# A change to a kernel

A Trainium2 kernel in raw Bass. Each change is traced through the code before it is run; then its result is given, and at the end why.

## The inputs

From the reference program:

~~~python
kernel_name = 'mk_prb_d4_jaxref_r8_775e81'
~~~

The reference program's inputs, by name, type and shape:

~~~text
L0_attn_inputs: float32 [16, 256, 128]
L0_attn_W_in: float32 [128, 512]
L0_attn_K_conv: float32 [4, 1, 256]
L0_attn_b_conv: float32 [256]
L0_attn_W_x: float32 [128, 96]
L0_attn_W_dt: float32 [64, 256]
L0_attn_b_dt: float32 [256]
L0_attn_A_log: float32 [256, 16]
L0_attn_D: float32 [256]
L0_attn_W_out: float32 [256, 128]
L0_attn_b_out: float32 [128]
L0_ffn_norm_weight: float32 [128]
L0_ffn_router_weight: float32 [16, 128]
L0_ffn_router_bias: float32 [16]
L0_ffn_fc1_weight: float32 [12, 512, 128]
L0_ffn_fc1_bias: float32 [12, 512]
L0_ffn_fc2_weight: float32 [12, 128, 512]
L0_ffn_fc2_bias: float32 [12, 128]
L0_ffn_constant_vectors: float32 [2, 128]
L1_attn_Wq: float32 [128, 128]
L1_attn_bq: float32 [128]
L1_attn_Wk: float32 [128, 128]
L1_attn_bk: float32 [128]
L1_attn_Wv: float32 [128, 128]
L1_attn_bv: float32 [128]
L1_attn_Wo: float32 [128, 128]
L1_attn_bo: float32 [128]
L1_ffn_w1: float32 [8, 352, 128]
L1_ffn_w2: float32 [8, 128, 352]
L1_ffn_w3: float32 [8, 352, 128]
L1_ffn_new_w1: float32 [1, 352, 128]
L1_ffn_new_w2: float32 [1, 128, 352]
L1_ffn_new_w3: float32 [1, 352, 128]
L1_ffn_gate_weight: float32 [8, 128]
L1_ffn_new_gate_weight: float32 [1, 128]
L1_ffn_gate_bias: float32 [1]
L2_attn_w_qkv: float32 [128, 384]
L2_attn_b_qkv: float32 [384]
L2_attn_a_q: float32 [8, 16]
L2_attn_b_q: float32 [16, 8]
L2_attn_a_v: float32 [8, 16]
L2_attn_b_v: float32 [16, 8]
L2_attn_w_proj: float32 [128, 128]
L2_attn_b_proj: float32 [128]
L2_ffn_ln_g: float32 [128]
L2_ffn_ln_b: float32 [128]
L2_ffn_attn_w: float32 [128, 128]
L2_ffn_attn_b: float32 [128]
L2_ffn_gate_w: float32 [128, 8]
L2_ffn_w1: float32 [8, 128, 512]
L2_ffn_b1: float32 [8, 512]
L2_ffn_w2: float32 [8, 512, 128]
L2_ffn_b2: float32 [8, 128]
L2_ffn_next_w: float32 [128, 128]
L2_ffn_next_b: float32 [128]
L3_attn_ln_g: float32 [128]
L3_attn_ln_b: float32 [128]
L3_attn_W_in: float32 [128, 640]
L3_attn_b_in: float32 [640]
L3_attn_W_out: float32 [256, 128]
L3_attn_b_out: float32 [128]
L3_attn_gamma_q: float32 [128]
L3_attn_beta_q: float32 [128]
L3_attn_gamma_k: float32 [128]
L3_attn_beta_k: float32 [128]
L3_ffn_wg: float32 [128, 8]
L3_ffn_w1: float32 [8, 128, 512]
L3_ffn_b1: float32 [8, 512]
L3_ffn_w2: float32 [8, 512, 128]
L3_ffn_b2: float32 [8, 128]
~~~

## The kernel

This version passes the check below. Parts that the changes do not touch are left out, as marked.

~~~python
from collections import namedtuple
from contextlib import ExitStack, contextmanager
import concourse.bass as bass
from concourse import mybir
F32 = mybir.dt.float32
BF16 = mybir.dt.bfloat16
I32 = mybir.dt.int32
ALU = mybir.AluOpType
ACT = mybir.ActivationFunctionType
AX_X = mybir.AxisListType.X
P = 128
D = 128
BATCH, T = 16, 256
N = BATCH * T
NT = N // P
QT = T // P
HEADS = 16
# ... lines 18 to 23 left out
DI, DS, DTR, TAPS = 256, 16, 64, 4
# ... lines 25 to 49 left out
def section(nc, title, *names):
    sems = [nc.alloc_semaphore(f"{title}_{n}") for n in names]
    with ExitStack() as ctx:
        def sb(name, shape, dt=F32):
            return ctx.enter_context(nc.sbuf_tensor(f"{title}_{name}", shape, dt))
# ... lines 55 to 59 left out
def setup(nc, g, t, x_in):
    with section(nc, "setup", "filled", "consts") as s, nc.Block() as block:
        @block.sync
        def _(sp):
# ... lines 64 to 68 left out
        def _(pool):
            for b, v in ((g.ident, 0.0), (g.ident_b, 0.0), (g.neg_b, 0.0), (g.ones_b, 1.0), (g.before, 0.0),
                         (g.ones_row, 1.0), (g.zeros, 0.0)):
                nc.gpsimd.memset(b[:], v).then_inc(s.filled, 1)
            nc.gpsimd.memset(g.blank[:], 0.0).then_inc(s.filled, 1)
            nc.gpsimd.memset(g.xn_row[:, :, D:ROW], 0.0).then_inc(s.filled, 1)
            pool.wait_ge(s.filled, 9)
# ... lines 76 to 87 left out
def normalise(nc, g, title, src, dst, dst_t, scale_col=None, bias_col=None, pool_job=None,
# ... lines 89 to 93 left out
    with section(nc, title, "cols_in", "stats_done", "aggr_done", "var_ready", "std_ready", "rstd_step", "xn_ready",
                 "turned", "t_ready", "job_done", "router_in", "router_scaled", "zeroed", "logits_done", "row_in", "r2_step",
                 "r2_sqrt", "xr_ready", "centre_set", "centred", "w_ready", *ROUTE, *MIX) as s:
        W = s.sb("router", [P, max(n_exp, 1)])
# ... lines 98 to 101 left out
        std = s.sb("std", [P, NT])
        rstd = g.rstd
        inv = s.sb("inv", [P, NT])
# ... lines 105 to 113 left out
        job = beside(s, s.sb) if beside else None
# ... lines 115 to 117 left out
        with nc.Block() as block:
            @block.sync
            def _(sp):
# ... lines 121 to 125 left out
                if router is not None:
                    sp.dma_start(W[:], router).then_inc(s.router_in, 16)
# ... lines 128 to 154 left out
            def _(pool):
# ... lines 156 to 160 left out
            def _(dve):
# ... lines 162 to 183 left out
                if router_scale is not None:
                    dve.wait_ge(s.router_in, 32)
                    nc.vector.tensor_scalar(W[:], W[:], wc[:, 0:1], None, ALU.mult).then_inc(s.router_scaled, 1)
# ... lines 187 to 203 left out
            def _(pe):
# ... lines 205 to 249 left out
            def _(act):
                def roots():
                    act.wait_ge(s.var_ready, 1)
                    nc.scalar.activation(std[:], rstd[:], ACT.Sqrt).then_inc(s.std_ready, 1)
# ... lines 254 to 264 left out
                for b in range(NT // G):
                    if raw and b == 2:
                        act.wait_ge(s.centred, 1)
                        nc.scalar.copy(W[:], g.ps[:, LB - 1, 0:n_exp]).then_inc(s.w_ready, 1)
# ... lines 269 to 303 left out
def mamba_front(nc, g, t, u, gate_d, delta, bc_d, r, disp, ybuf, scattered, f):
    SHIFTS = ((1, 0), (0, -1), (2, 1), (3, 2))
    AT_COUNT, AT_SIGMOID = 3, 3
    CH = 512
    NCH = N // CH
    W = 2 * DS
    FROM, BESIDE = 6, 5
    GROUP, LAG = 8, 8
    with section(nc, "front", *ROUTE, "xz_ready", "gate_ready", "gate_out0", "gate_out1", "act_done", "biased",
# ... lines 313 to 324 left out
        with ExitStack() as early:
            job = routing(nc, g, s, lambda name, shape, dt=F32: early.enter_context(
                nc.sbuf_tensor(f"route0_{name}", shape, dt)), t, "route0", E0, 2, CAP0, FIRST_MLP0, r, banks=(4, 5),
# ... lines 328 to 340 left out
        with nc.Block() as block:
            @block.sync
            def _(sp):
# ... lines 344 to 362 left out
                for p in range(2):
                    sp.wait_ge(gate_out[p], BATCH // 2 * 16)
                    sp.wait_ge(bc_out[p], NCH // 2 * 16)
                sp.wait_ge(s.rows_set, 32)
            @block.gpsimd
            def _(pool):
# ... lines 369 to 387 left out
            def _(pe):
# ... lines 389 to 438 left out
            def _(act):
# ... lines 440 to 482 left out
            def _(dve):
                def take(ch):
# ... lines 485 to 489 left out
                    nc.vector.tensor_copy(bc[:, ch % 2], g.ps[0:W, bc_bank(ch), :]).then_inc(s.bc_done, 1)
# ... lines 491 to 536 left out
def mamba_scan(nc, g, t, u, gate_d, delta, bc_d, disp, ybuf, r, scattered, f):
# ... lines 538 to 543 left out
    RING, HELD, AHEAD, HELD_X = 3, 4, 3, 4
    NE, CT = E0 - FIRST_MLP0, CAP0 // P
    W2, B1, B2, WN = FC * P, 2 * FC * P, 2 * FC * P + FC, 2 * FC * P + FC + D
    FIRST, SPACING = NT - SCATTERED_IN_FRONT + 3, 7
# ... lines 548 to 551 left out
    NGRP = NT // GRP
# ... lines 553 to 558 left out
    with section(nc, "scan", *names, "skip_made", "zeroed", "du_ready", "bu_made",
# ... lines 560 to 579 left out
        rows_in, stored = s.sems[:NGRP], (s.stored0, s.stored1)
# ... lines 581 to 600 left out
        with nc.Block() as block:
            @block.sync
            def _(sp):
# ... lines 604 to 626 left out
                def load_tokens(e):
                    if e >= HELD_X:
                        sp.wait_ge(stored[e % 2], ((e - HELD_X) // 2 + 1) * CT * 16)
# ... lines 630 to 644 left out
                for q in range(NQ):
# ... lines 646 to 658 left out
                    if q == Q_LOAD:
                        for p in range(2):
                            sp.wait_ge(stored[p], NE // 2 * CT * 16)
# ... lines 662 to 669 left out
            def _(pool):
# ... lines 671 to 674 left out
                def give_back(e, i):
# ... lines 676 to 678 left out
                    pool.indirect_dma_start(ybuf, bass.IndirectOffsetOnAxis(ap=place, axis=0), eyo[:, e % 2, i, :], None,
                                            bounds_check=ybuf.shape[0] - 1, oob_is_err=False).then_inc(stored[e % 2], 16)
# ... lines 681 to 706 left out
            def _(pe):
# ... lines 708 to 808 left out
            def _(act):
# ... lines 810 to 874 left out
            def _(dve):
# ... lines 876 to 882 left out
                def product(q):
                    dve.wait_ge(s.scan_done, q + 1)
                    dve.wait_ge(c_in[q % HELD], (q // HELD + 1) * 16)
                    if q >= RING:
                        dve.wait_ge(s.sum_done, (q - RING + 1) * DC)
# ... lines 888 to 895 left out
                def take_result(e):
                    dve.wait_ge(s.y_ready, e + 1)
                    if e >= 2:
                        dve.wait_ge(stored[e % 2], e // 2 * CT * 16)
# ... lines 900 to 911 left out
SCATTERED_IN_FRONT = 28
# ... lines 913 to 923 left out
def scatter_choice(nc, pool, done, disp, g, r, n):
    k, i = divmod(n, NT)
    pool.indirect_dma_start(disp, bass.IndirectOffsetOnAxis(ap=r.scat_i[:, k, i:i + 1], axis=0), g.xn_row[:, i, :], None,
                            bounds_check=disp.shape[0] - 1, oob_is_err=False).then_inc(done, 16)
def routing(nc, g, s, sb, t, title, n_exp, top, cap, first, r, banks=(1, 2), scale=None):
# ... lines 929 to 963 left out
    def sync(sp):
        if title == "route1":
            sp.dma_start(bias[:], t["f1_gate_b"].to_broadcast([P, E])).then_inc(s.r_in, 16)
    def tensor(pe):
        pe.wait_ge(s.r_chosen, 1)
        ch = chosen[:].rearrange("p t e -> p (t e)")
        nc.tensor.matmul(g.ps[:, POS, 0:NT * E], g.before[:], ch, start=True, stop=True)
        nc.tensor.matmul(g.ps[:, TOT, 0:NT * E], g.ones_b[:], ch, start=True, stop=True).then_inc(s.r_pos, 1)
# ... lines 972 to 979 left out
    def vector(dve):
        vector_choice(dve)
        vector_place(dve)
# ... lines 983 to 1108 left out
    job = Names()
    job.sync, job.tensor, job.scalar, job.vector, job.gpsimd = sync, tensor, scalar, vector, gpsimd
    job.vector_choice, job.vector_place = vector_choice, vector_place
    return job
def route_and_mix(nc, g, s, sb, t, r, k, in_done, m_out, later_loads):
    job = routing(nc, g, s, sb, t, "route1", E1, 2, None, 0, r, scale=g.rstd[:])
    mix = lora_mix(nc, g, s, sb, k, in_done, m_out)
    def tensor(pe):
        job.tensor(pe)
        mix.tensor(pe)
    def vector(dve):
        job.vector_choice(dve)
        mix.first(dve)
        job.vector_place(dve)
        mix.last(dve)
# ... lines 1124 to 1127 left out
def grouped(nc, g, s, sb, disp, ybuf, r, w13, w2):
# ... lines 1129 to 1137 left out
    stored = (s.stored0, s.stored1)
# ... lines 1139 to 1144 left out
    def sync(sp):
        for j in range(AHEAD1, NJ):
            sp.wait_ge(stored[j % 2], ((j - AHEAD1) // 2 + 1) * 16)
            load_tokens(sp, j)
# ... lines 1149 to 1213 left out
    def vector(dve):
        def take(j):
            if j >= NJ:
                return
            dve.wait_ge(s.turned, j + 1)
            nc.vector.tensor_copy(xt[:, j % 2, :], g.ps[:, 4 * (j % 2), 0:P]).then_inc(s.xt_ready, 1)
        def gated(j):
            if j >= NJ:
                return
            p = j % 2
            dve.wait_ge(s.a_ready, j + 1)
            dve.wait_ge(s.ab_ready, j + 1)
            if j >= 2:
                dve.wait_ge(s.y_ready, j - 1)
            nc.vector.tensor_tensor(rows(h[:, p]), g.ps[:, 4 * p + 2, 0:NH * P], rows(a[:, p]), ALU.mult).then_inc(s.h_ready, 1)
        def give(j):
            if j < 0:
                return
            p = j % 2
            dve.wait_ge(s.y_ready, j + 1)
            if j >= 2:
                dve.wait_ge(stored[p], j // 2 * 16)
            nc.vector.tensor_scalar(yo[:, p, :], g.ps[:, 4 * p + 3, 0:D], xin[:, j % AHEAD1, WEIGHT:WEIGHT + 1], None,
                                    ALU.mult).then_inc(s.y_out, 1)
        take(0)
        take(1)
        gated(0)
        for j in range(NJ):
            give(j - 1)
            take(j + 2)
            gated(j + 1)
        give(NJ - 1)
    def gpsimd(pool):
        nc.gpsimd.memset(wc[:, :, :, H1:H1_WIDE], 0.0).then_inc(s.pads_set, 1)
        for j in range(NJ):
            pool.wait_ge(s.y_out, j + 1)
            pool.indirect_dma_start(ybuf, bass.IndirectOffsetOnAxis(ap=xin[:, j % AHEAD1, ID:ID + 1].bitcast(I32), axis=0),
                                    yo[:, j % 2, :], None, bounds_check=2 * N - 1,
                                    oob_is_err=False).then_inc(stored[j % 2], 16)
        for p in range(2):
            pool.wait_ge(stored[p], len(range(p, NJ, 2)) * 16)
    job = Names()
    job.sync, job.tensor, job.scalar, job.vector, job.gpsimd = sync, tensor, scalar, vector, gpsimd
    job.first_tokens = first_tokens
    return job
def layer1(nc, g, t, m_out):
    with ExitStack() as c:
# ... lines 1261 to 1264 left out
        r.tile_e = c.enter_context(nc.sbuf_tensor("tile_e", [1, TILES1], I32))
# ... lines 1266 to 1269 left out
        m = c.enter_context(section(nc, "moe1", "scattered", "weights_in"))
        r.scattered, r.weights_in = m.scattered, m.weights_in
        w13 = c.enter_context(nc.sbuf_tensor("grouped_w13", [P, E1, 2 * H1], F32))
        w2 = c.enter_context(nc.sbuf_tensor("grouped_w2", [P, E1, len(H1_CUTS) * D], F32))
# ... lines 1274 to 1276 left out
        def prologue(loads, fill):
            with section(nc, "mixes", "mix_in0", "mix_in1") as mixes:
# ... lines 1279 to 1285 left out
                normalise(nc, g, "norm1", g.x, g.xn, g.xn_t, router=t["f1_gate"], n_exp=E1, disp=disp, prefetch=prefetch,
                          pool_job=pool_job, raw=True, table=ACT.Sigmoid,
                          beside=lambda s, sb: route_and_mix(nc, g, s, sb, t, r, k, mixes.sems, m_out, weights))
# ... lines 1289 to 1291 left out
def layer3(nc, g, t, out):
    with ExitStack() as c:
        r = Names()
        r.rows_i = c.enter_context(nc.sbuf_tensor("rows3", [P, 1, NT], I32))
        r.scat_i = c.enter_context(nc.sbuf_tensor("places3", [P, 1, NT], I32))
        r.w = c.enter_context(nc.sbuf_tensor("w3", [P, 1, NT], F32))
        disp = nc.dram_tensor("disp3", (E3 * CAP3, ROW), F32, kind="Internal").ap()
        ybuf = nc.dram_tensor("ybuf3", (N, D), F32, kind="Internal").ap()
        r.r2 = c.enter_context(nc.sbuf_tensor("factor3", [P, NT], F32))
        r.row = None
        gated_and_experts(nc, g, t, out, disp, ybuf, r)
def gated_and_experts(nc, g, t, out, disp, ybuf, r):
# ... lines 1304 to 1309 left out
    FIRST = 31
    HELD = 3
    GRP = 4
    NGRP = NT // GRP
    RESULTS = FIRST + NC + 5
    S_BANK, U_BANK, Z_BANK, V_BANK, O_BANK, TY_BANK, H_BANK = 0, 1, 2, 3, 4, 5, 6
    names = [f"gathered{j}" for j in range(NGRP)]
    with section(nc, "gau", *ROUTE, *names, "w_in", "xs_ready", "turned", "xt_ready",
# ... lines 1318 to 1331 left out
        ex_in, ew_in, stored = (s.ex_in0, s.ex_in1, s.ex_in2), (s.ew_in0, s.ew_in1), (s.stored0, s.stored1)
# ... lines 1333 to 1343 left out
        job = routing(nc, g, s, s.sb, t, "route3", E3, 1, CAP3, 0, r, banks=(H_BANK, TY_BANK), scale=g.rstd[:])
        r2 = r.r2
# ... lines 1346 to 1370 left out
        with nc.Block() as block:
            @block.sync
            def _(sp):
# ... lines 1374 to 1376 left out
                def load_tokens(e):
                    if e >= HELD:
                        for p in range(2):
                            sp.wait_ge(stored[p], landed(p, e - HELD + 1))
# ... lines 1381 to 1390 left out
                for p in range(2):
                    sp.wait_ge(stored[p], landed(p, E3))
# ... lines 1393 to 1404 left out
            def _(pool):
# ... lines 1406 to 1411 left out
                for i in range(NT):
                    pool.indirect_dma_start(disp, bass.IndirectOffsetOnAxis(ap=r.scat_i[:, 0, i:i + 1], axis=0),
                                            g.xn_row[:, i, :], None, bounds_check=disp.shape[0] - 1,
# ... lines 1415 to 1417 left out
                for c in range(NC):
                    lo, n = CUTS[c % 2]
                    pool.wait_ge(s.y_out, c + 1)
                    for i in range(n):
                        place = exin[:, c // 2 % HELD, lo + i, ID:ID + 1].bitcast(I32)
                        pool.indirect_dma_start(ybuf, bass.IndirectOffsetOnAxis(ap=place, axis=0), eyo[:, c % 2, i, :],
                                                None, bounds_check=N - 1, oob_is_err=False).then_inc(stored[c % 2], 16)
            @block.tensor
            def _(pe):
# ... lines 1427 to 1534 left out
                for step in range(STEPS):
                    b, j = divmod(step, 4)
                    c = step - FIRST
# ... lines 1538 to 1554 left out
            def _(act):
                def scaled_rows(b):
# ... lines 1557 to 1560 left out
                    for i in range(QT):
                        tile = b * QT + i
                        ins = nc.scalar.activation(xs[:, b % 4, i, :], g.xn[:, tile, :], ACT.Copy,
                                                   scale=r2[:, tile:tile + 1])
# ... lines 1565 to 1616 left out
                for step in range(STEPS):
                    b, j = divmod(step, 4)
                    c = step - FIRST
# ... lines 1620 to 1630 left out
            def _(dve):
# ... lines 1632 to 1683 left out
                def take_result(c):
# ... lines 1685 to 1688 left out
                    if c >= 2:
                        dve.wait_ge(stored[c % 2], landed(c % 2, c // 2))
# ... lines 1691 to 1703 left out
                for step in range(STEPS):
                    b, j = divmod(step, 4)
                    c = step - FIRST
# ... lines 1707 to 1718 left out
                    for n in combined_at(step):
                        combine(n)
                for n in range(NGRP):
                    if combine_step(n) >= STEPS:
# ... lines 1723 to 1754 stand in the diff
            if ch >= BANKS:
                pe.wait_ge((s.p_low_q, s.p_low_k)[m], ch - BANKS + 1)
            nc.tensor.matmul(bank(ch, m), w[:, m, :], g.xn_t[:, ch * CH:(ch + 1) * CH], start=True,
                             stop=True).then_inc((s.p_yq, s.p_yk)[m], 1)
        def subtract_high(ch):
            if not 0 <= ch < NCH:
                return
            for m, high, left in ((0, s.p_high_q, s.p_rem_q), (1, s.p_high_k, s.p_rem_k)):
                pe.wait_ge(high, ch + 1)
                nc.tensor.matmul(bank(ch, m), g.neg_b[:], parts[:, ch % PB, HIGH[m]], start=False,
                                 stop=True, skip_group_check=True).then_inc(left, 1)
        def subtract_mid(ch):
            if not 0 <= ch < NCH:
                return
            for m, mid, left in ((0, s.p_mid_q, s.p_last_q), (1, s.p_mid_k, s.p_last_k)):
                pe.wait_ge(mid, ch + 1)
                nc.tensor.matmul(bank(ch, m), g.neg_b[:], parts[:, ch % PB, MID[m]], start=False,
                                 stop=True, skip_group_check=True).then_inc(left, 1)
        pe.wait_ge(s.p_w_in, 64)
# ... lines 1774 to 1786 stand in the diff
            dve.wait_ge(ready, ch + 1)
            if part is HIGH and ch >= PB:
                dve.wait_ge(stored[ch % PB], ch // PB * 32)
            nc.vector.tensor_scalar(parts[:, ch % PB, part[0]], bank(ch, 0), b[:, 0:1], None, ALU.add).then_inc(done, 1)
        dve.wait_ge(s.p_w_in, 64)
# ... lines 1792 to 1800 stand in the diff
                return
            act.wait_ge(ready, ch + 1)
            if part is HIGH and ch >= PB:
                act.wait_ge(stored[ch % PB], ch // PB * 32)
            nc.scalar.activation(parts[:, ch % PB, part[1]], bank(ch, 1), ACT.Identity, bias=b[:, 1:2]).then_inc(done, 1)
        act.wait_ge(s.p_w_in, 64)
        for ch in range(NCH + 2):
            take(ch - 2, s.p_last_k, LOW, s.p_low_k)
# ... lines 1809 to 1815 stand in the diff
              ybuf=None, r=None, dense=None):
    PAIRS = HEADS // 2
    NP = BATCH * PAIRS
    NG = HEADS // 4
    LEAD = 12
    RING = 4
    BUFS = 4
    KR, KM = 48, 50
    HR = P // 2
    W = 3 * P if causal else 2 * T
# ... lines 1826 to 1828 left out
    O_BANK = 6
    FILLS = BUFS + 3
    MID = (6 if moe else 4) * PAIRS
    GRP = 4
# ... lines 1833 to 1839 stand in the diff
                  "y_ready", "y_out", "stored0", "stored1", "combined"]
    if dense:
        names += ["fc_in", "fw_in0", "fw_in1", "f_r2", "f_sqrt", "f_xs", "f_turned", "f_x2", "f_att", "f_xa", "f_up", "f_act",
                  "f_y", "f_yt", "f_z", "f_zb", "f_zg", "f_added"]
    with section(nc, title, *names, *PROJECT, "w_in", "filled", "ones_set", "consts", "biased", "qk_in0", "qk_in1", "qk_in2", "qk_in3",
# ... lines 1845 to 1851 left out
        qs = s.sb("qs", [P, BUFS, PAIRS, T], BF16)
        ks = s.sb("ks", [P, BUFS, PAIRS, T], BF16)
        vx = s.sb("vx", [P, 2, QT, HEADS, P // 4])
        mb = s.sb("mb", [P, 2, PAIRS, 2 * (3 if causal else 2)])
# ... lines 1856 to 1860 left out
        mx_in = (s.mx_in0, s.mx_in1)
        gathered = s.sems[:NGRP]
        p_w = s.sb("p_w", [P, 2, D])
        p_b = s.sb("p_b", [P, 2])
        def weights(sp):
            for i in range(2):
                sp.dma_start(p_w[:, i, :], project[2 * i]).then_inc(s.p_w_in, 16)
                sp.dma_start(p_b[:, i:i + 1], project[2 * i + 1]).then_inc(s.p_w_in, 16)
            for dst, src in ((bo_s, bo), (wv_s, wv), (wo_s, wo), (bv_s, bv)):
                sp.dma_start(dst[:], src).then_inc(s.w_in, 16)
        def load_half(sp, b, half):
            tok, p, at = slice(b * T, (b + 1) * T), b % BUFS, half * HR
            for row, n in ((0, 3), (3, 2), (5, 1)):
                sp.dma_start(qs[at + row * HD:at + (row + n) * HD, p], q_parts[
# ... lines 1875 to 1883 stand in the diff
            nc.gpsimd.memset(mb[:], 0.0).then_inc(s.filled, 1)
            for p in range(2):
                nc.gpsimd.memset(vx[:, p], 0.0).then_inc(s.filled, 1)
# ... lines 1887 to 1901 left out
                        n_consts += 3
                pool.wait_ge(s.consts, n_consts)
            pool.wait_ge(s.filled, FILLS)
# ... lines 1905 to 1927 stand in the diff
            return 2 * i % 3
        steps = range(-LEAD, NP + PAIRS)
        def top(eng, b):
            eng.wait_ge(s.mt_ready, b + 1)
            for half in range(2):
                eng.dma_start(qs[half * HR + KR:half * HR + KM, b % BUFS],
                              mt[half * 2 * PAIRS:(half + 1) * 2 * PAIRS, b % 2, :]).then_inc(mx_in[b % 2], 16)
        with nc.Block() as block:
            @block.sync
            def _(sp):
                def load(b):
                    if b % 2 == 0:
# ... lines 1940 to 1951 stand in the diff
                        job.first_tokens(sp)
                    if b + BUFS < BATCH:
                        sp.wait_ge(s.s_ready, (b + 1) * PAIRS)
                        load(b + BUFS)
                    if (moe or dense) and (b + 1) * PAIRS == MID:
                        job.sync(sp)
            @block.gpsimd
            def _(pool):
# ... lines 1960 to 1984 left out
                if dense:
                    pool.wait_ge(s.w_in, 64)
                    pool.wait_ge(s.p_low_q, NCH)
# ... lines 1988 to 1993 stand in the diff
                        i, (k, tile) = n // 2, divmod(n, NT)
                        if n % 2 == 0:
                            if 1 <= i < NCH:
                                pool.wait_ge(s.p_low_q, i)
                            elif NCH <= i < NCH + LEAD // 3:
                                pool.wait_ge(s.m_taken, 3 * (i - NCH + 1))
                            elif i >= NCH + LEAD // 3:
                                pool.wait_ge(s.p_ready, 2 * (i - NCH - LEAD // 3) + 1)
                        if tile == 0:
                            mark(k)
                        if n == 2 * NCH:
                            pool.wait_ge(s.w_in, 64)
                        pool.indirect_dma_start(disp, bass.IndirectOffsetOnAxis(ap=r.scat_i[:, k, tile:tile + 1], axis=0),
                                                g.xn_row[:, tile, :], None, bounds_check=disp.shape[0] - 1,
                                                oob_is_err=False).then_inc(r.scattered, 16)
                        if 2 * NCH <= n < 2 * NCH + NT:
                            add_bias(n - 2 * NCH)
# ... lines 2011 to 2021 left out
            def _(pe):
                def maximum(i):
                    b, j = divmod(i, PAIRS)
                    p, step = b % BUFS, i - LEAD
                    if j == 0:
                        pe.wait_ge(qk_in[p], (b // BUFS + 1) * LOADS)
                    if step >= 1:
                        pe.wait_ge(s.p_ready, step)
                    elif 1 <= i < BESIDE:
                        pe.wait_ge(s.m_taken, i)
                    elif i >= 3 + BESIDE:
                        pe.wait_ge(s.m_taken, i - 2)
                    for q in range(QT):
                        lo, hi = ((0, P), (P, 3 * P))[q] if causal else (q * T, (q + 1) * T)
                        for half in range(2):
                            rows_of = slice(half * HR, half * HR + KR)
                            ins = nc.tensor.matmul(g.ps[:, 2 * m_slot(i) + half, lo:hi],
                                                   qs[rows_of, p, j, q * P:(q + 1) * P], ks[rows_of, p, j, 0:hi - lo],
                                                   start=True, stop=not causal)
                        if causal:
                            for h in range(2):
                                for half in range(2):
                                    rows_of = slice(half * HR, (half + 1) * HR)
                                    ins = nc.tensor.matmul(g.ps[:, 2 * m_slot(i) + half, hi - P + h * HR:hi],
                                                           half_eye[rows_of, h, :], ahead_k[rows_of, h, h * HR:P],
                                                           start=False, stop=h == 1)
                    ins.then_inc(s.m_ready, 1)
                def scores(i):
                    b, j = divmod(i, PAIRS)
                    p = b % BUFS
                    if j == 0:
                        pe.wait_ge(mx_in[b % 2], (b // 2 + 1) * 32)
                    if i + LEAD - 2 < NP:
                        pe.wait_ge(s.m_taken, i + LEAD - 1)
# ... lines 2056 to 2073 left out
                def values(gi, k):
                    b, jg = divmod(gi, NG)
# ... lines 2076 to 2082 left out
                    for r in range(4):
                        i, half = 2 * gi + r // 2, r % 2
                        ins = nc.tensor.matmul(g.ps[r * 32:(r + 1) * 32, O_BANK, q0:T],
                                               vx[:, b % 2, k, 4 * jg + r, :],
                                               pr[:, i % RING, half, k * T:k * T + T - q0],
# ... lines 2088 to 2090 left out
                def turn_outputs(b, q):
                    pe.wait_ge(s.o_taken, (b + 1) * NG)
# ... lines 2093 to 2098 left out
                    for gi in range(NG):
                        ins = nc.tensor.transpose(g.ps[:, MISC, gi * P:(gi + 1) * P],
                                                  ot[:, b % 2, gi, q * P:(q + 1) * P], g.ident[:])
                    ins.then_inc(s.ot_turned, 1)
                def turn_back(b):
                    pe.wait_ge(s.n_done, 2 * b + 2)
                    for q in range(QT):
                        ins = nc.tensor.transpose(g.ps[:, MISC, q * P:(q + 1) * P], on[:, q, :], g.ident[:])
                    ins.then_inc(s.back_turned, 1)
                def turn_maximum(b):
                    pe.wait_ge(s.nm_ready, b + 1)
                    if b >= 2:
                        pe.wait_ge(s.back_done, b - 1)
                    elif b == 1:
                        pe.wait_ge(s.vx_ready, 1)
                    for q in range(QT):
                        ins = nc.tensor.matmul(g.ps[0:4 * PAIRS, MISC, q * P:(q + 1) * P],
                                               m2[:, q].rearrange("p g a j -> p (g a j)"), g.ident_b[:],
                                               start=True, stop=True)
                    ins.then_inc(s.turned_nm, 1)
# ... lines 2119 to 2125 left out
                def project_out(b):
                    pe.wait_ge(s.back_done, b + 1)
                    pe.wait_ge(s.vx_ready, min(b + 3, BATCH))
                    for q in range(QT):
                        ins = nc.tensor.matmul(g.ps[:, MISC, q * D:(q + 1) * D], on_t[:, q * P:(q + 1) * P], wo_s[:],
                                               start=True, stop=True)
# ... lines 2132 to 2138 stand in the diff
                        pe.wait_ge(s.m_taken, MID + LEAD)
                        pe.wait_ge(s.p_ready, MID)
                        pe.wait_ge(s.o_taken, MID // 2 - 1)
                        pe.wait_ge(s.out_done, MID // PAIRS - 1)
# ... lines 2143 to 2150 stand in the diff
                        values(step // 2 - 1, step % 2)
                    if b >= 1 and j in (OT0, OT1):
                        turn_outputs(b - 1, j - OT0)
                    if b >= 1 and j == BACK:
                        turn_back(b - 1)
                    if 1 <= b + 1 < BATCH and j == TURN:
                        turn_maximum(b + 1)
# ... lines 2158 to 2162 left out
            def _(act):
                if dense:
                    job.root(act)
                parts.scalar(act)
                nc.scalar.preload_act_table(ACT.Exp)
                def exponent(i):
                    act.wait_ge(s.s_ready, i + 1)
                    if i >= RING:
                        act.wait_ge(s.pv_done, i // 2 - 1)
                    at = 2 * s_slot(i)
                    nc.scalar.activation(pr[:, i % RING], g.ps[:, at:at + 2, 0:W], ACT.Exp,
                                         scale=scale).then_inc(s.p_ready, 1)
                def take_outputs(gi):
                    act.wait_ge(s.pv_done, gi + 1)
                    nc.scalar.copy(ot[:, gi // NG % 2, gi % NG, :], g.ps[:, O_BANK, 0:T]).then_inc(s.o_taken, 1)
                for step in steps:
                    b, j = divmod(step, PAIRS)
                    if 4 <= step <= NP + 2 and step % 2 == 0:
                        take_outputs(step // 2 - 2)
# ... lines 2182 to 2187 stand in the diff
                        act.wait_ge(s.back_turned, b)
                        nc.scalar.copy(on_t[:], g.ps[:, MISC, 0:T]).then_inc(s.back_done, 1)
                    if 0 <= b + 1 < BATCH and j == TURN:
                        act.wait_ge(s.turned_nm, b + 2)
                        if b >= 1:
                            act.wait_ge(mx_in[(b + 1) % 2], (b - 1) // 2 * 32 + 32)
# ... lines 2194 to 2200 stand in the diff
                if dense:
                    job.variance(dve)
                dve.wait_ge(s.w_in, 64)
                def reduce(i):
                    b, j = divmod(i, PAIRS)
                    dve.wait_ge(s.m_ready, i + 1)
                    at = 2 * m_slot(i)
                    if causal:
                        v.tensor_reduce(mb[:, b % 2, j, :].rearrange("p (g n) -> p g n", g=2),
                                        g.ps[:, at:at + 2, 0:W].rearrange("p g (n k) -> p g n k", k=P),
                                        AX_X, ALU.max).then_inc(s.m_taken, 1)
                    else:
                        v.tensor_reduce(mb[:, b % 2, j, :],
                                        g.ps[:, at:at + 2, :].rearrange("p g (n k) -> p (g n) k", k=T),
                                        AX_X, ALU.max).then_inc(s.m_taken, 1)
                def split_maximum(b):
                    c = Chain(dve, s.m_step, b * (3 if causal else 1))
                    dve.wait_ge(s.m_taken, (b + 1) * PAIRS)
                    if b >= 1:
                        dve.wait_ge(s.turned_nm, b)
                    found = mb[:, b % 2].rearrange("p j (g n) -> p j g n", g=2)
                    if causal:
                        c.add(v.tensor_copy(m[:, :, :, 0], found[:, :, :, 0]))
                        c.step(v.tensor_tensor(m[:, :, :, 1], found[:, :, :, 1], found[:, :, :, 2], ALU.max))
                        found = m[:]
                    c.step(v.tensor_copy(m2[:, :, :, 0, :], found.rearrange("p j g n -> p n g j")))
                    v.tensor_tensor(m2[:, :, :, 1, :], found.rearrange("p j g n -> p n g j"), m2[:, :, :, 0, :],
                                    ALU.subtract).then_inc(s.nm_ready, 1)
                def normal(b, q):
                    dve.wait_ge(s.ot_turned, 2 * b + q + 1)
                    if b >= 1:
                        dve.wait_ge(s.back_turned, b)
                    o = g.ps[:, MISC, :].rearrange("p (h i) -> p h i", i=P // 4)
                    v.reciprocal(rc[:, q, :], o[:, :, HD]).then_inc(s.r_step, 1)
# ... lines 2235 to 2241 stand in the diff
                        job.factor(dve)
                    if (moe or dense) and step == MID:
                        dve.wait_ge(s.out_done, MID // PAIRS - 1)
                        job.vector(dve)
                    if BESIDE <= step + LEAD < NP:
                        reduce(step + LEAD)
                        if (step + LEAD) % PAIRS == PAIRS - 1:
                            split_maximum((step + LEAD) // PAIRS)
                    if b >= 1 and j in (OT0, OT1):
                        normal(b - 1, j - OT0)
                    if 0 <= b + 1 < BATCH and j == VALUES:
                        dve.wait_ge(s.v_ready, b + 2)
                        v.tensor_tensor(vx[:, (b + 1) % 2, :, :, 0:HD],
                                        g.ps[:, MISC, 0:QT * D].rearrange("p (k h d) -> p k h d", k=QT, h=HEADS),
                                        bv_s[:, None, :].to_broadcast([P, QT, D]).rearrange(
                                            "p k (h d) -> p k h d", h=HEADS), ALU.add).then_inc(s.vx_ready, 1)
                    if b >= 1 and j == OUT:
# ... lines 2259 to 2262 left out
                        if dense and step >= MID:
# ... lines 2264 to 2295 left out
    def tensor(pe):
        for i in range(2):
            pe.wait_ge(s.m_mixed, i + 1)
            nc.tensor.matmul(g.ps[:, weights[i], 0:P], w[:, i, :], mix[:, i, :], start=True, stop=True)
            if i == 0:
                ins = nc.tensor.matmul(g.ps[:, B_BANK, 0:1], mix[:, 0, :], bi[:, 0:1], start=True, stop=True)
            else:
                ins = nc.tensor.matmul(g.ps[:, B_BANK, P:2 * P], bi[:, 1:2].to_broadcast([P, P]), mix[:, 1, :],
                                       start=True, stop=True)
            ins.then_inc(s.m_both, 1)
# ... lines 2306 to 2317 left out
    job = Names()
    job.products, job.tensor, job.first, job.last = product, tensor, first, last
    return job
def attn2(nc, g, t, m):
    qp = nc.dram_tensor("q2_parts", (3, D, N), BF16, kind="Internal").ap()
    kp = nc.dram_tensor("k2_parts", (3, D, N), BF16, kind="Internal").ap()
    def prologue(loads, fill):
# ... lines 2325 to 2332 stand in the diff
    W2, B1, B2, WN = FC * P, 2 * FC * P, 2 * FC * P + FC, 2 * FC * P + FC + 1
    H_BANK, A_BANK, Y_BANK, T_BANK, Z_BANK = 0, 4, 5, 6, 7
    w = sb("fw", [P, 2, WN])
    ht = sb("ht", [P, FC, C])
    aw = sb("aw", [P, D])
    nw = sb("nw", [P, D])
    ab = sb("ab", [P, 1])
# ... lines 2340 to 2349 stand in the diff
    yt = sb("yt", [P, C])
    zb = sb("zb", [P, C])
    z = sb("z", [P, C])
# ... lines 2353 to 2365 left out
    def sync(sp):
        for e in range(2, E2):
            sp.wait_ge(s.f_yt, e - 1)
            load_weights(sp, e)
    def root(act):
        act.wait_ge(s.f_r2, 3)
        nc.scalar.activation(std[:], var[:], ACT.Sqrt).then_inc(s.f_sqrt, 1)
    def variance(dve):
        second_variance(nc, g, dve, s.f_r2, var)
    def factor(dve):
        second_root(nc, dve, s.f_r2, s.f_sqrt, var, std, inv, r2)
    def gpsimd(pool):
        pool.wait_ge(s.f_r2, 8)
        for e in range(E2):
            for i, tile in enumerate(tiles(e)):
                ins = nc.gpsimd.tensor_scalar(xs[:, e, i, :], g.xn[:, tile, :], r2[:, tile:tile + 1], None, ALU.mult)
# ... lines 2382 to 2473 left out
    def vector(dve):
        v = nc.vector
        def residual(e):
            if e >= E2:
                return
            dve.wait_ge(s.f_att, e + 1)
            if e >= 2:
                dve.wait_ge(s.f_up, (e - 1) * FC)
            v.scalar_tensor_tensor(out=xa[:, e % 2].rearrange("p (m t) -> p m t", m=MB),
                                   in0=g.ps[:, A_BANK, :].rearrange("p (m t) -> p m t", m=MB), scalar=ab[:, 0:1],
                                   in1=run_of(g.xn_t[:], e), op0=ALU.add, op1=ALU.add).then_inc(s.f_xa, 1)
        def result(e):
            dve.wait_ge(s.f_y, e + 1)
            if e >= 1:
                dve.wait_ge(s.f_z, e)
            v.tensor_scalar(yt[:], g.ps[:, Y_BANK, :], w[:, e % 2, B2:B2 + 1], None, ALU.add).then_inc(s.f_yt, 1)
        def following(e):
            if e < 0:
                return
            dve.wait_ge(s.f_z, e + 1)
            if e >= 1:
                dve.wait_ge(s.f_zg, e)
            v.tensor_tensor(zb[:].rearrange("p (k d) -> p k d", d=D),
                            g.ps[:, Z_BANK, :].rearrange("p (k d) -> p k d", d=D),
                            nb[:, None, :].to_broadcast([P, CT, D]), ALU.add).then_inc(s.f_zb, 1)
        def add(e):
            if e < 0:
                return
            dve.wait_ge(s.f_zg, e + 1)
            xs_e = g.x[:].rearrange("p (m t) d -> p m t d", m=MB)[:, :, 2 * e:2 * e + 2, :]
            v.tensor_tensor(xs_e, xs_e, z[:].rearrange("p (m t d) -> p m t d", m=MB, d=D),
                            ALU.add).then_inc(s.f_added, 1)
        residual(0)
        for e in range(E2):
            residual(e + 1)
            following(e - 1)
            result(e)
            add(e - 1)
        following(E2 - 1)
        add(E2 - 1)
    job = Names()
    job.weights, job.sync, job.gpsimd, job.tensor, job.scalar, job.vector = weights, sync, gpsimd, tensor, scalar, vector
    job.root, job.variance, job.factor = root, variance, factor
    return job
def layer0(nc, g, t, x_in):
    with ExitStack() as l:
# ... lines 2520 to 2524 left out
        m = l.enter_context(section(nc, "moe0", "scattered", "taps_in", "taps_scaled", "scan_in", "bias_in"))
        u = l.enter_context(nc.sbuf_tensor("u", [P, DC, N], F32))
        delta = l.enter_context(nc.sbuf_tensor("delta", [P, DC, N], F32))
        r = Names()
        r.const_w = l.enter_context(nc.sbuf_tensor("const_w0", [P, 2, NT], F32))
        r.scat_i = l.enter_context(nc.sbuf_tensor("places0", [P, 2, NT], I32))
        r.w = l.enter_context(nc.sbuf_tensor("w0", [P, 2, NT], F32))
        r.r2 = l.enter_context(nc.sbuf_tensor("factor0", [P, NT], F32))
        r.row = t["f0_norm"].to_broadcast([P, D])
        r.bias = l.enter_context(nc.sbuf_tensor("router_bias0", [P, E0], F32))
# ... lines 2535 to 2537 left out
        f.a_neg = l.enter_context(nc.sbuf_tensor("a_neg", [P, DC, DS], F32))
        f.d_col = l.enter_context(nc.sbuf_tensor("d_col", [P, DC], F32))
        f.near_last = l.enter_context(nc.sbuf_tensor("near_last", [P, NT - ADDED_IN_FRONT, D], F32))
        f.w_out = l.enter_context(nc.sbuf_tensor("w_out_m", [P, DC, D], F32))
        with ExitStack() as c:
            f.bc = c.enter_context(nc.sbuf_tensor("b_conv", [P, DC], F32))
            f.w = c.enter_context(nc.sbuf_tensor("w_in_sb", [P, 2 * DI], F32))
            f.wk = c.enter_context(nc.sbuf_tensor("w_taps", [P, TAPS, DI], F32))
# ... lines 2546 to 2560 left out
def program(nc, t, out):
    with ExitStack() as ctx:
        def sb(name, shape, dt=F32):
            return ctx.enter_context(nc.sbuf_tensor(name, shape, dt))
        g = Names()
        g.ps = ctx.enter_context(nc.psum_tensor("banks", [P, 8, 512], F32))
# ... lines 2567 to 2574 left out
        g.before = sb("before", [P, P], BF16)
# ... lines 2576 to 2582 left out
        with section(nc, "load", "x_in0", "x_in1", "x_in2", "x_in3") as s:
# ... lines 2584 to 2588 left out
def layouts(i):
# ... lines 2590 to 2607 left out
    def pack(w1, b1, w2, b2):
        w1, b1, w2, b2 = (np.asarray(a) for a in (w1, b1, w2, b2))
        e, _, f = w1.shape
# ... lines 2611 to 2627 left out
    by_d = np.arange(D).reshape(HEADS // 2, 2, HD).transpose(2, 1, 0).ravel()
# ... lines 2629 to 2639 left out
    for m, order in (("q", by_d), ("v", np.arange(D))):
        a, b = np.asarray(i["L2_attn_a_" + m]), np.asarray(i["L2_attn_b_" + m])
        rank = a.shape[1]
        big_a = np.zeros((HEADS, rank, HEADS, HD), a.dtype)
        big_b = np.zeros((HEADS, rank, HEADS, HD), b.dtype)
        for h in range(HEADS):
# ... lines 2646 to 2666 left out
def kernel(**inputs):
# ... lines 2668 to 2672 left out
    t = {name: nc.dram_tensor(name, a.shape, mybir.dt.from_np(a.dtype), kind="ExternalInput").ap()
# ... lines 2674 to 2678 left out
~~~

## The check

Each version is built for the chip and then run in the instruction-level simulator with its race detector on. The run must end, and the outputs must be finite and agree with the reference within bounds. A version can fail by a data race, a semaphore race, a deadlock, NaN or inf, wrong values, a read of memory that it has not written, or a refusal by the build. The simulator fills memory that was never written with NaN and refuses most reads of bytes that still belong to an earlier tile.

## Change 1, to the kernel above

~~~diff
--- before.py
+++ after.py
@@ -1723,32 +1723,27 @@
                         combine(n)
 PROJECT = ("p_w_in", "p_yq", "p_yk", "p_high_q", "p_high_k", "p_rem_q", "p_rem_k", "p_mid_q", "p_mid_k", "p_last_q",
            "p_last_k", "p_low_q", "p_low_k", "p_stored0", "p_stored1", "p_stored2",
-           "p_stored3")
-def projections(nc, g, s, sb, w, b, q_parts, k_parts, early_load):
+           "p_stored3", "p_stored4", "p_stored5", "p_stored6")
+def projections(nc, g, s, sb, w, b, q_parts, k_parts):
     CH = 512
     NCH = N // CH
-    EARLY, PB, BANKS = 1, 4, 3
+    PB, BANKS, FIRST = 7, 3, 6
     parts = sb("p_parts", [P, PB, 6, CH], BF16)
-    stored = (s.p_stored0, s.p_stored1, s.p_stored2, s.p_stored3)
+    stored = (s.p_stored0, s.p_stored1, s.p_stored2, s.p_stored3, s.p_stored4, s.p_stored5, s.p_stored6)
     HIGH, MID, LOW = (0, 5), (1, 4), (2, 3)
     def bank(ch, m):
         return g.ps[:, 2 * (ch % BANKS) + m, :]
-    def sync(sp):
-        for ch in range(NCH):
-            for m, out, low in ((0, q_parts, s.p_low_q), (1, k_parts, s.p_low_k)):
-                sp.wait_ge(low, ch + 1)
-                sp.dma_start(out[:, :, ch * CH:(ch + 1) * CH].rearrange("a r t -> r a t"),
-                             parts[:, ch % PB, 3 * m:3 * m + 3]).then_inc(stored[ch % PB], 16)
-            if ch == EARLY:
-                sp.wait_ge(stored[0], 32)
-            if EARLY <= ch < EARLY + 4:
-                early_load(sp, (ch - EARLY) // 2, (ch - EARLY) % 2)
+    def store(sp, ch):
+        for m, out, low in ((0, q_parts, s.p_low_q), (1, k_parts, s.p_low_k)):
+            sp.wait_ge(low, ch + 1)
+            sp.dma_start(out[:, :, ch * CH:(ch + 1) * CH].rearrange("a r t -> r a t"),
+                         parts[:, ch % PB, 3 * m:3 * m + 3]).then_inc(stored[ch % PB], 16)
     def chunk_stored(eng, ch):
         eng.wait_ge(stored[ch % PB], (ch // PB + 1) * 32)
     def all_stored(eng):
         for ch in range(NCH - PB, NCH):
             chunk_stored(eng, ch)
-    def tensor(pe, beside):
+    def tensor(pe, maximum, turn_maximum):
         def product(ch, m):
             if not 0 <= ch < NCH:
                 return
@@ -1774,13 +1769,16 @@
         for ch in range(NCH + 2):
             product(ch, 0)
             subtract_mid(ch - 2)
+            if ch >= FIRST:
+                maximum(2 * (ch - FIRST))
             product(ch, 1)
             subtract_high(ch - 1)
-            if ch >= NCH - 1:
-                beside(ch - NCH + 1)
+            if ch >= FIRST:
+                maximum(2 * (ch - FIRST) + 1)
+        turn_maximum(0)
         pe.wait_ge(s.p_low_q, NCH)
         pe.wait_ge(s.p_low_k, NCH)
-    def vector(dve, beside):
+    def vector(dve, reduce, split_maximum):
         def take(ch, ready, part, done):
             if not 0 <= ch < NCH:
                 return
@@ -1792,9 +1790,12 @@
         for ch in range(NCH + 2):
             take(ch, s.p_yq, HIGH, s.p_high_q)
             take(ch - 2, s.p_last_q, LOW, s.p_low_q)
+            if ch >= FIRST:
+                reduce(2 * (ch - FIRST))
             take(ch - 1, s.p_rem_q, MID, s.p_mid_q)
-            if ch >= NCH - 1:
-                beside(ch - NCH + 1)
+            if ch >= FIRST:
+                reduce(2 * (ch - FIRST) + 1)
+        split_maximum(0)
     def scalar(act):
         def take(ch, ready, part, done):
             if not 0 <= ch < NCH:
@@ -1809,7 +1810,7 @@
             take(ch, s.p_yk, HIGH, s.p_high_k)
             take(ch - 1, s.p_rem_k, MID, s.p_mid_k)
     job = Names()
-    job.sync, job.tensor, job.vector, job.scalar = sync, tensor, vector, scalar
+    job.store, job.tensor, job.vector, job.scalar = store, tensor, vector, scalar
     job.chunk_stored, job.all_stored = chunk_stored, all_stored
     return job
 def attention(nc, g, title, prologue, project, wv, bv, wo, bo, q_parts, k_parts, causal, scale, moe=None, disp=None,
@@ -1833,7 +1834,7 @@
     NGRP = NT // GRP
     FIRST_GRP = MID // PAIRS // 2
     NCH = N // 512
-    BESIDE = 3
+    BESIDE = 8
     names = [f"gathered{j}" for j in range(NGRP)]
     if moe:
         names += [f"x_in{j}" for j in range(AHEAD1)] + ["marked", "paired", "turned", "xt_ready", "ab_ready", "a_ready", "h_ready", "up_half", "w_copied", "pads_set",
@@ -1875,9 +1876,6 @@
                     0:n, :, tok].rearrange("a (d g j) t -> g (a d) j t", g=2, j=PAIRS)[half]).then_inc(qk_in[p], 16)
                 sp.dma_start(ks[at + row * HD:at + (row + n) * HD, p], k_parts[
                     3 - n:3, :, tok].rearrange("a (d g j) t -> g (a d) j t", g=2, j=PAIRS)[half]).then_inc(qk_in[p], 16)
-        def early_load(sp, b, half):
-            sp.wait_ge(s.filled, FILLS)
-            load_half(sp, b, half)
         def fill(pool):
             for p in range(BUFS):
                 nc.gpsimd.memset(ks[:, p], -1.0).then_inc(s.filled, 1)
@@ -1905,23 +1903,25 @@
             nc.gpsimd.memset(vx[:, :, :, :, HD:HD + 1], 1.0).then_inc(s.ones_set, 1)
             pool.wait_ge(s.ones_set, 1)
         prologue(weights, fill)
-        m = s.sb("m", [P, PAIRS, 2, QT])
-        m2 = s.sb("m2", [P, QT, 2, 2, PAIRS], BF16)
-        mt = s.sb("mt", [4 * PAIRS, 2, T], BF16)
-        with ExitStack() as early:
-            parts = projections(nc, g, s, lambda name, shape, dt=F32: early.enter_context(
-                nc.sbuf_tensor(f"{title}_{name}", shape, dt)), p_w, p_b, q_parts, k_parts, early_load)
         pr = s.sb("pr", [P, RING, 2, W])
         ot = s.sb("ot", [P, 2, NG, T])
         rc = s.sb("rc", [P, 2, HEADS])
         on = s.sb("on", [P, QT, D])
         on_t = s.sb("on_t", [P, T])
+        m = s.sb("m", [P, PAIRS, 2, QT])
+        if dense:
+            roots = [s.sb(n, [P, NT]) for n in ("var", "std", "inv", "r2")]
+        m2 = s.sb("m2", [P, QT, 2, 2, PAIRS], BF16)
+        mt = s.sb("mt", [4 * PAIRS, 2, T], BF16)
+        with ExitStack() as early:
+            parts = projections(nc, g, s, lambda name, shape, dt=F32: early.enter_context(
+                nc.sbuf_tensor(f"{title}_{name}", shape, dt)), p_w, p_b, q_parts, k_parts)
         if moe:
             gb = s.sb("gb", [P, NT, D])
             result_rows = (g.xn, gb)
             job = moe(s, s.sb)
         if dense:
-            job = dense(s, s.sb)
+            job = dense(s, s.sb, roots)
         def m_slot(i):
             return 3 if i < BESIDE else (2 * (i - LEAD) + 1) % 3
         def s_slot(i):
@@ -1940,12 +1940,19 @@
                         parts.chunk_stored(sp, b // 2)
                     for half in range(2):
                         load_half(sp, b, half)
-                parts.sync(sp)
+                sp.wait_ge(s.filled, FILLS)
+                parts.store(sp, 0)
+                load(0)
+                load(1)
+                for ch in range(1, 4):
+                    parts.store(sp, ch)
                 load(2)
+                sp.wait_ge(mx_in[0], 32)
+                for ch in range(4, NCH):
+                    parts.store(sp, ch)
+                load(3)
                 for b in range(BATCH - 1):
                     top(sp, b + 1)
-                    if b == 0:
-                        load(3)
                     if b == 2 and dense:
                         job.weights(sp)
                     if moe and (b + 1) * PAIRS == MID:
@@ -1988,6 +1995,7 @@
                     for i in range(0, NT, 2):
                         nc.gpsimd.tensor_tensor(g.x[:, i:i + 2, :], g.x[:, i:i + 2, :],
                                                 bo_s[:, None, :].to_broadcast([P, 2, D]), ALU.add).then_inc(s.biased, 2)
+                    parts.all_stored(pool)
                     job.gpsimd(pool)
                 if moe:
                     for n in range(2 * NT):
@@ -2132,7 +2140,7 @@
                     ins.then_inc(s.out_ready, 1)
                 if causal:
                     pe.wait_ge(s.consts, 15)
-                parts.tensor(pe, maximum)
+                parts.tensor(pe, maximum, turn_maximum)
                 for step in steps:
                     b, j = divmod(step, PAIRS)
                     if (moe or dense) and step == MID:
@@ -2143,8 +2151,6 @@
                         job.tensor(pe)
                     if 0 <= step < NP:
                         scores(step)
-                    if step + LEAD == PAIRS:
-                        turn_maximum(0)
                     if BESIDE <= step + LEAD < NP:
                         maximum(step + LEAD)
                     if 2 <= step <= NP + 1:
@@ -2182,6 +2188,8 @@
                     if (moe or dense) and step == MID:
                         job.scalar(act)
                         nc.scalar.preload_act_table(ACT.Exp)
+                    if step == PAIRS:
+                        parts.all_stored(act)
                     if 0 <= step < NP:
                         exponent(step)
                     if b >= 1 and j == BACK:
@@ -2194,7 +2202,6 @@
                         nc.scalar.copy(mt[:, (b + 1) % 2, :], g.ps[0:4 * PAIRS, MISC, 0:T]).then_inc(s.mt_ready, 1)
                         if b == -1:
                             top(act, 0)
-                            parts.all_stored(act)
             @block.vector
             def _(dve):
                 v = nc.vector
@@ -2235,7 +2242,7 @@
                     dve.wait_ge(s.r_step, 2 * b + q + 1)
                     v.tensor_tensor(on[:, q, :].rearrange("p (h d) -> p h d", d=HD), o[:, :, 0:HD],
                                     rc[:, q, :, None].to_broadcast([P, HEADS, HD]), ALU.mult).then_inc(s.n_done, 1)
-                parts.vector(dve, reduce)
+                parts.vector(dve, reduce, split_maximum)
                 for step in steps:
                     b, j = divmod(step, PAIRS)
                     if dense and step == 0:
@@ -2325,8 +2332,8 @@
         normalise(nc, g, "norm2", g.x, g.xn, g.xn_t, prefetch=loads, pool_job=lambda pool, rows_done: fill(pool))
     attention(nc, g, "att2", prologue, (m.wq[:], m.bq[:], t["a2_wk"], t["a2_bk"]), m.wv[:], m.bv[:], t["a2_wo"],
               t["a2_bo"].to_broadcast([P, D]), qp, kp, False, HD ** -0.5,
-              dense=lambda s, sb: dense_experts(nc, g, s, sb, t))
-def dense_experts(nc, g, s, sb, t):
+              dense=lambda s, sb, roots: dense_experts(nc, g, s, sb, t, roots))
+def dense_experts(nc, g, s, sb, t, roots):
     MB, RUN = 2, N // 2 // E2
     C = MB * RUN
     CT = C // P
@@ -2340,10 +2347,7 @@
     nb = sb("nb", [P, D])
     ln_g = sb("ln_g", [P, 1])
     ln_b = sb("ln_b", [P, 1])
-    var = sb("var", [P, NT])
-    std = sb("std", [P, NT])
-    inv = sb("inv", [P, NT])
-    r2 = sb("r2", [P, NT])
+    var, std, inv, r2 = roots
     xs = sb("xs", [P, E2, CT, D])
     x2 = sb("x2_t", [P, 2, C])
     xa = sb("xa", [P, 2, C])
~~~

### Trace

1. The diff in its order, facts only.
 - `PROJECT` gains `p_stored4..6`. `projections` has `PB` 4→7, `FIRST`=6 and `p_parts` [P,7,6,512] bf16. `sync` is replaced by `store(sp, ch)`.
 - PE, DVE: two maxima and two reduces per chunk from ch 6, then `turn_maximum(0)` / `split_maximum(0)`. `BESIDE` 3→8. `early_load` goes.
 - Allocation: `pr, ot, rc, on, on_t`, and for dense `roots`, now precede `p_parts`. `gb` and the job buffers come after it is freed.
 - SP: `filled` wait, store 0, loads 0 and 1, stores 1-3, load 2, wait on `mx_in[0]`, stores 4-7, load 3.
 - Pool gains `all_stored` before the dense job. Act's `all_stored` moves from `top(act, 0)` to step 8. The step-loop `turn_maximum(0)` goes. The dense job takes `roots`.

2. Counts of `stored`. NCH=8 and PB=7, so chunks 0..6 use semaphores 0..6 and chunk 7 uses semaphore 0. Each chunk adds 2·16=32. `take` of HIGH at ch=7 waits `stored[0] >= 32`, which only chunk 0's two stores can meet, since chunk 7's store follows that very take. `all_stored` covers chunks 1..7: 32 on semaphores 1..6 and 64 on 0. All 8 chunks are covered.

3. Can the new SP wait `mx_in[0] >= 32` hang? It needs `top(act, 0)`, hence `mt_ready` 1, `turned_nm` 1, `nm_ready` 1 and `m_taken` 8. `maximum(0..7)` all have b=0 and need only `qk_in[0]`, loaded after store 0. The projection loops need a freed slot only at ch=7, slot 0, stored already. Stores 4..7 are not needed by any of these. Maxima 8..15 need `qk_in[1]`, issued before the wait. The chain ends with nothing held behind SP.

4. Cross-engine order at ch=6. PE: product(6,0), subtract_mid(4), maximum(0), product(6,1), subtract_high(5), maximum(1). DVE: HIGH 6, LOW 4, reduce(0), MID 5, reduce(1). maximum(1) waits `m_taken` 1; reduce(0) needs product(6,0), subtract_mid(4) and maximum(0), all earlier on PE. Act's HIGH 6 waits for product(6,1), but subtract_high(5) needs only HIGH 5. At ch=9, maximum(6) waits `m_taken` 6 from reduce(5) at ch=8; maximum(7) waits reduce(6). `split_maximum(0)` then meets `m_taken` 8, and PE's `turn_maximum(0)` follows. No cycle appears.

5. PSUM. Chunks use `2 * (ch % 3) + m`, banks 0..5; maxima 0..7 use slot 3, banks 6 and 7, each waiting for the previous reduce. Does the first use after `BESIDE` collide? i=8 gives (−7)%3=2, banks 4,5; i=9 slot 1; i=10 slot 0. These have no `m_taken` wait, but PE has waited `p_low_q` and `p_low_k` to 8, the last reads of banks 0..5. i=11 is slot 2 again and waits `m_taken` 9, reduce(8). i=12 is slot 1 and waits 10. scores(0) in banks 0,1 waits `m_taken` 11, reduce(10). The three slots are each released before reuse.

6. `turn_maximum(0)` is issued earlier, into MISC. `nm_ready` 1 follows reduce(7), so a maximum in banks 6 or 7 is no longer being read. The value of MISC and the value projection's own waits are in omitted lines. The printed users (`turn_maximum(1)` after `vx_ready` 1, act copy on `turned_nm` 1) retain their order, and moving turn 0 earlier does not put it behind the value projection. `values` writes O_BANK from step 2, later on PE than the `nm_ready` wait.

7. Is batch 0 reduced twice or skipped? The step loop covers i from 8; its first split is at i=15, giving b=1. The loop's `turn_maximum(b + 1)` covers 1 onward. Each batch is treated once.

8. Aliasing, the main suspicion: act's wait now comes after exponent(0..7), which write `pr`. Could `pr` overlay bytes still being stored from? It is allocated before `p_parts` while both live, as are `ot, rc, on, on_t`, so the overlay is gone. `roots` likewise: `variance`, `root` and `factor` write them early, beside the projections, and they have their own bytes. `p_parts` takes 7·6·512·2=43008 bytes, against 24576 before, and is overlaid only by `gb` and the job buffers.

9. Dense writers into that range. Pool's `xs` follow the added `parts.all_stored(pool)`. SP's `job.weights` is at b=2, after `top(sp, 3)` waits `mt_ready` 4; act gives that in block 2, after its step-8 `all_stored`. Act's job begins at step 32. DVE's job follows `normal(0, q)`, whose `ot_turned` needs `o_taken` 4, made by act at step 10. All are ordered after the stores.

10. Moe writers. `first_tokens(sp)` is at b=5, after `top(sp, 6)` waits `mt_ready` 7, again past act's step 8. Pool's scatter loop ends with i=31, waiting `p_ready` 2·19+1=39, so exponent(38), past step 8. `job.gpsimd`'s `wc` memset position is omitted, as is `mark`; no printed line puts either target in the overlay before that point. DVE and act moe work is at step 48.

11. Loads and q/k slots. load(0), load(1) need chunk 0, load(2), load(3) chunk 1; `load` waits on even b and SP order carries it to odd b. Slots 0..3 are first uses, so load(3) before `top(sp, 1)` overwrites nothing. load(14) waits `stored[0] >= 64`, chunk 7. `filled` 7 is waited before all loads, replacing the one in `early_load`. `top(sp, b+1)` for slot (b+1)%4 still follows the `s_ready` wait at iteration b−3. `top(act, 0)` writes rows 48..49 and 112..113, outside the loaded rows 0..47 and 64..111 that maxima read.

12. Semaphore `mx_in[0]`: only act's two DMAs of top 0 can reach 32 before SP's wait, since top 2 is issued by SP afterward. `mt` slot reuse keeps act's wait for b>=1.

13. Names and space. `roots` is built under `if dense` and passed to a three-argument lambda; `turn_maximum` and `split_maximum` are defined above their use. The early peak now adds `pr` and others (moe: 12288+8192+128·1+1024+1024=22656 bytes) under 43008. The base and job sizes are partly omitted, so the total cannot be formed; the later jobs are themselves tens of KiB (`gb` 16384 alone, `xs` likewise).

14. Weighing: no race or cycle found. The riskiest access is the job buffers overlaying `p_parts` while stores 4..7 are late; it closes with `parts.all_stored(act)` at step 8, carried by `mt_ready`, and by `parts.all_stored(pool)`. The remaining doubt is the unformed space total and omitted early writers. The forecast is a pass.

Verdict before the run: it passes the check (chance of passing: 80 in 100).

### Result

The version passed the check. It also gave the right result on a Trainium2 chip.

## Why change 1 passed

A near version failed with a data race:

~~~text
RaceCondition: Single-core race (core 0)
WRITE(att2_inv) without proper synchronization with prior op READ(att2_p_parts) that updates att2_p_stored2 to 32, but this WRITE only waited on att2_p_stored2 >= 0 since its last clear or decrement (56 increments before that are not counted). The prior op is SDMA packets on HWDGE queue of SP (qSPDynamicHW) engines 0,1,2,3,4,5,6,7,8,9,10,11,12,13,14,15 (#721 on engine 0).
[cut]
~~~

From that version to this one:

~~~diff
--- before.py
+++ after.py
@@ -1910,4 +1910,6 @@
         on_t = s.sb("on_t", [P, T])
         m = s.sb("m", [P, PAIRS, 2, QT])
+        if dense:
+            roots = [s.sb(n, [P, NT]) for n in ("var", "std", "inv", "r2")]
         m2 = s.sb("m2", [P, QT, 2, 2, PAIRS], BF16)
         mt = s.sb("mt", [4 * PAIRS, 2, T], BF16)
@@ -1920,5 +1922,5 @@
             job = moe(s, s.sb)
         if dense:
-            job = dense(s, s.sb)
+            job = dense(s, s.sb, roots)
         def m_slot(i):
             return 3 if i < BESIDE else (2 * (i - LEAD) + 1) % 3
@@ -1994,4 +1996,5 @@
                         nc.gpsimd.tensor_tensor(g.x[:, i:i + 2, :], g.x[:, i:i + 2, :],
                                                 bo_s[:, None, :].to_broadcast([P, 2, D]), ALU.add).then_inc(s.biased, 2)
+                    parts.all_stored(pool)
                     job.gpsimd(pool)
                 if moe:
@@ -2330,6 +2333,6 @@
     attention(nc, g, "att2", prologue, (m.wq[:], m.bq[:], t["a2_wk"], t["a2_bk"]), m.wv[:], m.bv[:], t["a2_wo"],
               t["a2_bo"].to_broadcast([P, D]), qp, kp, False, HD ** -0.5,
-              dense=lambda s, sb: dense_experts(nc, g, s, sb, t))
-def dense_experts(nc, g, s, sb, t):
+              dense=lambda s, sb, roots: dense_experts(nc, g, s, sb, t, roots))
+def dense_experts(nc, g, s, sb, t, roots):
     MB, RUN = 2, N // 2 // E2
     C = MB * RUN
@@ -2345,8 +2348,5 @@
     ln_g = sb("ln_g", [P, 1])
     ln_b = sb("ln_b", [P, 1])
-    var = sb("var", [P, NT])
-    std = sb("std", [P, NT])
-    inv = sb("inv", [P, NT])
-    r2 = sb("r2", [P, NT])
+    var, std, inv, r2 = roots
     xs = sb("xs", [P, E2, CT, D])
     x2 = sb("x2_t", [P, 2, C])
~~~

The weakest place is the memory that `p_parts` gives back. It is now 7·6·512·2 = 43008 bytes per partition, and the dense job's buffers are allocated after it is freed. In the old order, `pr` (16384 bytes) and `ot` (8192) came first after the release. They add up to exactly the old 24576, so `var`, `std`, `inv` and `r2` likely lay clear of it.

Now `pr` and `ot` precede `p_parts`. DVE calls `job.factor(dve)` at step 0, while act's wait for all the stores, `parts.all_stored(act)`, stands at step 8. In the near version the four small buffers were allocated inside `dense_experts`. Its message names WRITE(att2_inv) against an SP store still reading `att2_p_parts`, with `att2_p_stored2` due to reach 32 and nothing waited for. Here `roots` is allocated before `p_parts`, so that write touches other bytes.

The second added line, `parts.all_stored(pool)`, covers `xs`. Pool's own `pool.wait_ge(s.f_r2, 8)` waits for DVE's `factor` at step 0, and nothing printed puts the stores of chunks 1 to 7 before that; only chunk 0's store is ordered, through `stored[0]` and `load(1)`. No version that lacks that line alone was run. The later printed writers follow act's step 8 through `mt_ready`, `o_taken` or `p_ready`, or stand after it on act itself.

The deciding rule comes from the message: a write over bytes that a DMA still reads needs proper synchronization with that DMA, such as a wait on its semaphore. The DMA skill page agrees that only the full count shows completion.

The trace in hindsight. The forecast was right. Steps 8 and 9 decided it: own bytes for `roots`, and `parts.all_stored(pool)` before `xs`. One phrase in step 8 is false: `variance`, `root` and `factor` write "early, beside the projections". `factor` is called at step 0, after `parts.vector(dve, reduce, split_maximum)` has returned; only the stores can still be in flight then, which is exactly the near version's race. The counts in steps 2, 5, 10, 11 and 13 recount correctly. Step 10 rests on left-out lines (`mark`, the `wc` memset's position) and does not test `add_bias`, whose body is also left out. Step 13 left the space total open; the build and the run settle that, and show no race in those unseen writers. The chip result was right as well.

To carry over. When a change enlarges a temporary buffer, or reorders allocations around its release, list each buffer that now falls on its bytes and find, for each writing engine, a wait that covers every DMA that reads them; a wait placed later on another engine does not cover an early writer.
